# A change to a kernel

A Trainium2 kernel in Tile. Each change is traced through the code before it is run; then its result is given, and at the end why.

## The kernel

This version passes the check below. Parts that the changes do not touch are left out, as marked.

~~~python
from contextlib import ExitStack
import concourse.bass as bass
import concourse.tile as tile
from concourse import mybir
from concourse.masks import make_causal_mask, make_identity
from concourse._compat import with_exitstack
F32 = mybir.dt.float32
AF = mybir.ActivationFunctionType
ALU = mybir.AluOpType
AX = mybir.AxisListType
PSUM = bass.MemoryType.PSUM
P = 128
SIZES = (4,) * 8
NH = 16
DK = 16
MASKED = -1e30
LN_EPS = 1e-5
@with_exitstack
def decoder_layer(ctx: ExitStack, tc: tile.TileContext, a: dict, out: bass.AP):
    nc = tc.nc
    x, cx = a["x"], a["ctx_1024"]
    B, S, D = x.shape
    SK = cx.shape[1]
    NE, NS, _ = a["L0_ffn_slot_embeds"].shape
    HID = a["L0_ffn_w1"].shape[2]
    ND = D // P
    NHC = HID // P
    NG = len(SIZES)
    assert sum(SIZES) == B
    FIRST = [sum(SIZES[:g]) for g in range(NG)]
    WHERE = [(g, b) for g in range(NG) for b in range(SIZES[g])]
    GM = max(SIZES)
    NTM = GM * S
    HPC = P // DK
    HG = 4
    NQ = 4
    KC = [(k, min(P, SK - k)) for k in range(0, SK, P)]
    NKF = SK // P
    QUADS = [(c, r) for c in range(ND) for r in range(2)]
    NXP = 3
    QB, QN = 32, S // 4
    SQ = 4 * QB
    NKB = -(-SK // P)
    def pool(name, bufs, **kw):
        return ctx.enter_context(tc.tile_pool(name=name, bufs=bufs, **kw))
# ... lines 46 to 55 left out
    wpool = pool("expw", 1)
    ltp = pool("ltp", NE // 2)
    ep = pool("ep", 2)
    wk = pool("wk", 2)
    COL, PIPE, HOP, LOAD = 0.00084, 0.25, 0.15, 1.28
    pe = {"t": 0.0, "slow": 1.25}
    waiting = {e: [] for e in ("DVE", "ACT", "POOL", "SP")}
    idle_from = {"DVE": 0.0, "ACT": 8.0, "POOL": 6.0, "SP": 0.0}
    tables = {"now": None, "gelus": 0}
    class Buf:
        def __init__(self, make=None, prev=None, before=(), ap=None, root=None, psum=False):
            self.make, self.prev, self.before, self.ap, self.root = make, prev, before, ap, root
            self.psum = psum
            self.writes, self.uses = [], []
        def get(self):
            if self.root is not None:
                return self.root.get()
            if self.ap is None:
                assert self.prev is None or self.prev.ap is not None
                self.ap = self.make()
            return self.ap
        def may(self):
            r = self.root or self
            return r.ap is not None or r.prev is None or r.prev.ap is not None
        def part(self):
            return Buf(root=self, before=self.before)
        def used(self, by):
            self.uses.append(by)
            if self.root is not None:
                self.root.uses.append(by)
        def written(self, by):
            self.writes.append(by)
            if self.root is not None:
                self.root.writes.append(by)
            self.used(by)
        def again(self):
            return Buf(ap=self.ap, before=self.uses)
    class Ring:
        def __init__(self, pool_, shape, name, bufs, psum=False):
            self.pool, self.shape, self.name, self.bufs = pool_, shape, name, bufs
            self.psum, self.past = psum, []
        def tile(self, name):
            return self.pool.tile(self.shape, F32, tag=self.name, name=name, bufs=self.bufs)
        def due(self, n=1):
            k = len(self.past) - self.bufs
            return [u for i in range(n) if 0 <= k + i < len(self.past) for u in self.past[k + i].uses]
        def new(self, name=None):
            k = len(self.past) - self.bufs
            b = Buf(
                make=lambda: self.tile(name or self.name), prev=self.past[-1] if self.past else None,
                before=self.past[k].uses if k >= 0 else (), psum=self.psum,
            )
            self.past.append(b)
            return b
    class Kept(Ring):
        def __init__(self, tiles, psum=False):
            Ring.__init__(self, None, None, None, len(tiles), psum)
            self.tiles, self.first = tiles, []
        def new(self, name=None):
            k = len(self.past)
            before = self.past[k - self.bufs].uses if k >= self.bufs else self.first
            self.past.append(Buf(ap=self.tiles[k % self.bufs], before=before, psum=self.psum))
            return self.past[-1]
    class Job:
        def __init__(self, dur, lag, emit, deps, writes, table, prio):
            self.dur, self.lag, self.emit, self.deps = dur, lag, emit, deps
            self.writes, self.table, self.prio = writes, table, prio
            self.end = self.ready = None
        def when(self):
            if self.ready is None:
                t = ends(self.deps + [u for b in self.writes for u in b.before])
                if t is None or not all(b.may() for b in self.writes):
                    return None
                self.ready = t + HOP
            return self.ready
    def ends(items):
        t = 0.0
        for i in items:
            e = i if isinstance(i, float) else i.end
            if e is None:
                return None
            t = max(t, e)
        return t
    def job(engine, dur, emit, reads=(), writes=(), table=None, prio=1, lag=None):
        deps = []
        for b in reads:
            if b.psum and not b.writes:
                b.written(pe["t"] + PIPE)
            deps += b.writes
        for b in writes:
            deps += b.uses
        j = Job(dur, dur if lag is None else lag, emit, deps, writes, table, prio)
        for b in reads:
            b.used(j)
        for b in writes:
            b.written(j)
        waiting[engine].append(j)
        return j
    def vec(dur, emit, reads, writes, **kw):
        return job("DVE", dur, emit, reads, writes, **kw)
    def act(dur, emit, reads, writes, **kw):
        return job("ACT", dur, emit, reads, writes, **kw)
    def gps(dur, emit, reads, writes, **kw):
        return job("POOL", dur, emit, reads, writes, **kw)
    def choice(engine):
        best = None
        for k, j in enumerate(waiting[engine]):
            w = j.when()
            if w is None or (j.table == "exp" and 0 < tables["gelus"] < NHC):
                continue
            s = max(idle_from[engine], w, 0.0)
            switch = LOAD if j.table and j.table != tables["now"] else 0.0
            key = (s + switch, j.prio, k)
            if best is None or key < best[0]:
                best = key, s, switch, j
        return best
    def run():
        while True:
            found = [(c[1], e, c) for e in waiting if (c := choice(e)) is not None]
            if not found:
                return None
            s, e, (_, _, switch, j) = min(found, key=lambda f: f[0])
# ... lines 178 to 180 left out
            j.emit()
            if j.table:
                tables["now"] = j.table
            if j.prio < 0:
                tables["gelus"] -= 1
            idle_from[e] = s + switch + j.dur
            j.end = s + switch + j.lag
    def advance(*times):
        nxt = run()
        ahead = [t for t in (*times, nxt) if t is not None and t > pe["t"]]
        assert ahead, "nothing left that could go on"
        pe["t"] = min(ahead)
    def hold(items, fill=None):
        while True:
            run()
            t = ends(items)
            if t is not None and (t == 0.0 or t + HOP <= pe["t"]):
                return
            if fill is None or not fill():
                advance(None if t is None else t + HOP)
    def spend(cols, passes, share):
        pe["t"] += passes * (COL * cols / share + (0.012 if share > 1 else 0.0)) * pe["slow"]
    def size(ap):
        n = 1
        for d in ap.shape[1:]:
            n *= d
        return n
    def matmul(out, lhsT, rhs, share=1, **kw):
        nc.tensor.matmul(out, lhsT=lhsT, rhs=rhs, **kw)
        spend(max(size(rhs), size(lhsT) if share == 1 else 0), 2, share)
    def transpose(out, in_, identity):
        nc.tensor.transpose(out, in_, identity)
        spend(size(identity), 1, 1)
    class Banks(Ring):
        def __init__(self, pools, past=()):
            Ring.__init__(self, None, None, None, 2 * len(pools), psum=True)
            self.pools, self.past = pools, list(past)
        def tile(self, name):
            p, tag = self.pools[(len(self.past) - 1) % len(self.pools)]
            return p.tile([P, 512], F32, tag=tag, name=name)
    rings = {
        "small": Banks([(ps_m, "mm"), (ps_b, "big")]), "big": None,
        "pairs": Kept(
            [ps_s.tile([P, 2, 512], F32, tag=f"sc{i}", name=f"sc{i}") for i in range(2)], psum=True
        ),
    }
    def bank(name, ring="small", fill=None):
        hold(rings[ring].due(), fill)
        b = rings[ring].new(name)
        b.get()
        return b
    class Need:
        def __init__(self, *reads, banks=1, pairs=0, exps=None, when=None, t=0.0):
            self.reads, self.banks, self.pairs = reads, banks, pairs
            self.exps, self.when, self.t = exps, when, t
        def time(self):
            items = [w for b in self.reads for w in b.writes]
            if self.banks:
                items += rings["small"].due(self.banks)
            if self.pairs:
                items += rings["pairs"].due(self.pairs)
            t = ends(items)
            return None if t is None else max(t + HOP, self.t)
    def free(when):
        return Need(banks=0, when=when)
    class Steps:
        def __init__(self, it):
            self.it, self.need, self.result = it, Need(banks=0), None
        def blocked(self):
            return self.it is None or (self.need.when is not None and not self.need.when())
        def time(self):
            return None if self.blocked() else self.need.time()
        def fits(self):
            t = self.time()
            return t is not None and t <= pe["t"]
        def step(self):
            reads = self.need.reads
            try:
                self.need = next(self.it)
            except StopIteration as end:
                self.it, self.result = None, end.value
            for b in reads:
                b.used(pe["t"])
    def drive(goal, *streams):
        while goal.it:
            run()
            ready = [s for s in streams if s.fits()]
            if ready:
                ready[0].step()
            else:
                advance(*(s.time() for s in streams))
        return goal.result
    ident = const.tile([P, P], F32, name="ident")
    make_identity(nc, ident)
    mhalf = const.tile([P, NE], F32, name="mhalf")
    nc.gpsimd.memset(mhalf, -0.5)
    NB1 = NE * NHC
    NROW = NB1 + 4 * ND
    gg = const.tile([P, ND], F32, name="gg")
    BQ, BK, NGM, SGM = NB1, NB1 + ND, NB1 + 2 * ND, NB1 + 3 * ND
    half = const.tile([P, 2], F32, name="half")
    qhalf = const.tile([P, 2], F32, name="qhalf")
    bvB = const.tile([P, D], F32, name="bvB")
    boB = const.tile([P, D], F32, name="boB")
    rope = const.tile([P, 2, 2, S], F32, name="rope")
    causal = const.tile([S, S], F32, name="causal")
    ones = const.tile([S, P], F32, name="ones")
    def fixed(shape, name):
        return Buf(ap=const.tile(shape, F32, name=name))
    cols = fixed([P, NROW], "cols")
    snT = fixed([P, ND, NE * NS], "snT")
    vpad = const.tile([P, len(KC), NH, 32], F32, name="vpad")
    vals = [Buf(ap=vpad[:, i]) for i in range(len(KC))]
    spad = fixed([S, NH, 32], "spad")
    wT = {}
    raws = {}
    def ring(pool_, shape, name, bufs):
        return Ring(pool_, shape, name, bufs)
    R = {
# ... lines 300 to 314 left out
        "kT": ring(two, [P, ND, SK], "kT", 2), "xqT": Kept(
            [const.tile([P, ND, 2, SQ], F32, name=f"xqT{i}") for i in range(2)]
# ... lines 317 to 331 left out
    spare = const.tile([1, 1], F32, name="spare")
    def warm(table):
        if tables["now"] != table:
            f = AF.Exp if table == "exp" else AF.Gelu
            act(0.2, lambda: nc.scalar.activation(spare, mhalf[:1, :1], f), [], [], table=table, prio=2)
    def padded(t):
        return t.rearrange("k (m r) (u d) -> k m (r u) d", r=2, d=DK)[:, :, 0::3, :]
    def pairs(t):
        return t.rearrange("k (m r d) -> k m r d", r=2, d=DK)
    def load_raw(nm, at):
        raw = R["hT"].new(f"raw{nm}")
        v = raw.get().rearrange("p (c d) -> p c d", c=ND)
        nc.scalar.dma_start(out=v, in_=a[f"L0_attn_{nm}"].rearrange("(c p) d -> p c d", p=P))
        raw.written(at)
        raws[nm] = raw
    def turn_raw(nm):
        raw = raws.pop(nm)
        v = raw.get().rearrange("p (c d) -> p c d", c=ND)
        ps = bank(f"ps{nm}")
        pv = ps.get().rearrange("p (c o) -> p c o", c=ND)
        for oc in range(ND):
            for dc in range(ND):
                transpose(
                    pv[:, dc, oc * P : (oc + 1) * P], v[:, oc, dc * P : (dc + 1) * P], ident
                )
        wT[nm] = fixed([P, ND, D], f"wT{nm}")
        vec(0.69, lambda: nc.vector.tensor_copy(wT[nm].ap, pv), [ps], [wT[nm]], prio=0)
    def load_constants():
        load_raw("Wk", 5.5)
        load_raw("Wq", 8.0)
        nc.scalar.dma_start(out=rope, in_=a["rope"].rearrange("p (m f) n -> p m f n", f=2))
        load_raw("Wv", 11.0)
        load_raw("Wo", 12.5)
        rows = Buf(ap=one.tile([P, P], F32, name="rows"))
        for r0, src in (
            (BQ, a["L0_xattn_bq"].rearrange("(c p) -> c p", p=P)),
            (BK, a["L0_xattn_bk"].rearrange("(c p) -> c p", p=P)),
            (0, a["L0_ffn_b1"].rearrange("e (c p) -> (e c) p", p=P)),
            (NGM, a["L0_ffn_norm_gamma"].rearrange("(c p) -> c p", p=P)),
            (SGM, a["L0_ffn_slot_norm_gamma"].rearrange("(c p) -> c p", p=P)),
        ):
            nc.scalar.dma_start(out=rows.ap[r0 : r0 + src.shape[0], :], in_=src)
        rows.written(14.0)
        for k, nm in enumerate(("Wk", "Wq", "Wv", "Wo")):
            w = wT["x" + nm] = fixed([P, ND, D], f"xw{nm}")
            nc.scalar.dma_start(
                out=w.ap, in_=a[f"L0_xattn_{nm}"].rearrange("(c p) o -> p c o", p=P)
            )
            w.written(15.5 + 1.5 * k)
        nc.scalar.dma_start(out=bvB, in_=a["L0_xattn_bv"].partition_broadcast(P))
        nc.scalar.dma_start(out=boB, in_=a["L0_xattn_bo"].partition_broadcast(P))
        se = Buf(ap=wpool.tile([P, NE, D], F32, tag="w1", name="se"))
        nc.scalar.dma_start(out=se.ap, in_=a["L0_ffn_slot_embeds"].rearrange("e s d -> s e d"))
        se.written(26.0)
        return rows, se
    def make_constants():
        hmask = stat.tile([P, HPC], F32, name="hmask", bufs=1)
        nc.gpsimd.memset(hmask, 1.0)
        for base, cm, step in ((0, 1, -DK), (DK - 1, -1, DK)):
            nc.gpsimd.affine_select(
                out=hmask, in_=hmask, compare_op=ALU.is_ge, fill=0.0,
                base=base, pattern=[[step, HPC]], channel_multiplier=cm,
            )
        make_causal_mask(nc, causal, mask_val=MASKED)
        nc.gpsimd.memset(ones, 1.0)
        def halves():
            nc.vector.tensor_reduce(
                half, hmask.rearrange("p (g r) -> p r g", r=2), axis=AX.X, op=ALU.add
            )
            nc.vector.tensor_scalar(qhalf, half, float(DK) ** -0.5, None, ALU.mult)
        vec(0.4, halves, [], [], prio=3)
        gps(1.5, lambda: nc.gpsimd.memset(spad.ap, 0.0), [], [spad], prio=3)
        for i in range(2):
            sc = rings["pairs"].tiles[i]
            zeros = vec(0.1, lambda sc=sc: nc.vector.memset(sc, 0.0), [], [], prio=3)
            rings["pairs"].first.append(zeros)
            zeros = gps(
                0.6, lambda i=i: nc.gpsimd.memset(R["xqT"].tiles[i], 0.0), [], [], prio=3
            )
            R["xqT"].first.append(zeros)
        gps(4.0, lambda: nc.gpsimd.memset(vpad, 0.0), [], vals, prio=3)
    def turn_rows(rows):
        ps = bank("ps_cols")
        transpose(ps.get()[:, :NROW], rows.ap[:NROW], ident[:NROW, :NROW])
        def take():
            nc.vector.tensor_copy(cols.ap, ps.get()[:, :NROW])
            nc.vector.tensor_tensor(
                gg, cols.ap[:, NGM : NGM + ND], cols.ap[:, SGM : SGM + ND], ALU.mult
            )
        vec(0.35, take, [ps], [cols], prio=0)
    def slots(se):
        n2 = Buf(ap=stat.tile([P, NE], F32, name="n2", bufs=1))
        rn = Buf(ap=stat.tile([P, NE], F32, name="rn", bufs=1))
        for e in range(NE):
            sq = R["xpT"].new("sq")
            act(
                0.55,
                lambda e=e, sq=sq: nc.scalar.activation(
                    sq.get().rearrange("p r c h u -> p (r c h u)")[:, :D], se.ap[:, e, :], AF.Square, accum_out=n2.ap[:, e : e + 1]
                ),
                [se], [sq, n2], prio=3,
            )
        vec(0.15, lambda: nc.vector.tensor_scalar(n2.ap, n2.ap, 1e-24, None, ALU.max), [n2], [n2], prio=3)
        gps(0.57, lambda: nc.gpsimd.tensor_tensor(rn.ap, n2.ap, mhalf[:, :NE], ALU.pow), [n2], [rn])
        parts = []
        for e in range(NE):
            parts.append(Buf(ap=se.ap, before=se.uses))
            vec(
                0.3,
                lambda e=e: nc.vector.tensor_scalar(
                    se.ap[:, e, :], se.ap[:, e, :], rn.ap[:, e : e + 1], float(D) ** 0.5,
                    ALU.mult, ALU.mult,
                ),
                [rn], [parts[e]], prio=3,
            )
        for dc in range(ND):
            for e0 in range(0, NE, 4):
                yield Need(*parts[e0 : e0 + 4], cols)
                ps = bank("ps_sn")
                for e in range(e0, e0 + 4):
                    transpose(
                        ps.get()[:, (e - e0) * NS : (e - e0 + 1) * NS],
                        se.ap[:, e, dc * P : (dc + 1) * P],
                        ident,
                    )
                vec(
                    0.75,
                    lambda ps=ps, dc=dc, e0=e0: nc.vector.tensor_scalar(
                        snT.ap[:, dc, e0 * NS : (e0 + 4) * NS], ps.get(), gg[:, dc : dc + 1], None,
# ... lines 461 to 465 left out
    def load_x(g, lag=9.0):
        if g < NG and g not in xs:
            t = xs[g] = R["x"].new("x")
            n, f = SIZES[g], FIRST[g]
            j = job(
                "SP", 0.4,
                lambda: nc.sync.dma_start(
                    out=t.get()[:, :n], in_=x[f : f + n].rearrange("b n d -> n b d")
                ),
                [], [t], lag=lag,
            )
            for i in range(n):
                r = res[f + i] = t.part()
                r.writes.append(j)
                r.uses.append(j)
    def residual(b):
        g, i = WHERE[b]
        return xs[g].get()[:, i, :]
# ... lines 484 to 498 left out
    def transposed(xh, at, write, dst):
        ps = bank("ps_xhT")
        for dc in range(ND):
            transpose(
                ps.get()[:, dc * S : (dc + 1) * S], at()[:, dc * P : (dc + 1) * P], ident[:S, :S]
            )
        act(
            0.32,
            lambda: nc.scalar.copy(
                write(), ps.get()[:, : ND * S].rearrange("p (c n) -> p c n", c=ND)
            ),
            [ps], [dst], prio=0,
        )
    def turned(b, then=None):
        mv, rstd = layer_stats(b)
        xh = R["xh"].new()
# ... lines 515 to 527 left out
    def widened(rinv, heads, dur, n=S):
        wide = R["wide"].new()
        vec(
            dur,
            lambda: nc.vector.tensor_copy(
                wide.get()[:n, :heads], rinv.get().unsqueeze(2).to_broadcast([n, heads, DK])
            ),
            [rinv], [wide], prio=0,
        )
        return wide
    def spread(wide, heads, m=S):
        n = heads * DK // P
        w = wide.get()[:m, :heads].rearrange("n h d -> n (h d)")
        ps = bank("ps_rb")
        for c in range(n):
            transpose(ps.get()[:, c * m : (c + 1) * m], w[:, c * P : (c + 1) * P], ident[:m, :m])
        rb = R["rb"].new()
        act(
            0.15 + 0.09 * n,
            lambda: nc.scalar.copy(rb.get()[:, : n * m], ps.get()[:, : n * m]), [ps], [rb], prio=0,
        )
        return rb
    def project_out(b, oT, w):
        po = bank("ps_o")
        for dc in range(ND):
            matmul(
                po.get()[:S, :D], lhsT=oT.get()[:, dc, :], rhs=w.ap[:, dc, :],
                start=(dc == 0), stop=(dc == ND - 1),
            )
        vec(
            0.43,
            lambda: nc.vector.tensor_tensor(residual(b), po.get()[:S, :D], residual(b), ALU.add),
            [po, res[b]], [res[b]], prio=0,
        )
    SWAP = [i ^ 1 for i in range(32)]
    def rotation(xhT):
        ps = bank("ps_qk")
        for m, nm in enumerate(("Wq", "Wk")):
# ... lines 566 to 573 left out
        def by(v):
            return v.rearrange("p (m c n) -> p m c n", m=2, c=ND)
        def table(f):
            return rope[:, :, f, :].unsqueeze(2).to_broadcast([P, 2, ND, S])
        n = 2 * ND * S
        t, u, kT = R["ropet"].new(), R["ropeu"].new(), R["rotk"].new()
# ... lines 580 to 591 left out
        def keys_():
            for r in range(2):
                nc.scalar.activation(
                    kT.get()[:, :, r, :], by(t.get())[:, 1], AF.Copy, scale=half[:, r : r + 1]
                )
        act(0.9, keys_, [t], [kT])
        return t, kT
    def self_v(xhT):
        pv = bank("ps_v")
        for dc in range(ND):
            matmul(
                pv.get()[:S, :D], lhsT=xhT.get()[:, dc, :], rhs=wT["Wv"].ap[:, dc, :],
                start=(dc == 0), stop=(dc == ND - 1),
            )
        new = state["spad"] = state["spad"].again()
        act(0.38, lambda: nc.scalar.copy(padded(spad.ap), pairs(pv.get()[:S, :D])), [pv], [new], prio=0)
    def self_scores(t, kT):
        p = R["p"].new()
        sums, nmax, rinv = R["sums"].new(), R["nmax"].new(), R["rinv"].new()
        qT = t.get().rearrange("p (m c n) -> p m c n", m=2, c=ND)[:, 0]
        sc = [rings["pairs"].new("sc") for _ in range(2)]
# ... lines 613 to 710 left out
    def near(b, ahead):
        last = FIRST[state["group"] + 1] + SIZES[state["group"] + 1]
        return b < last + (ahead if state["group"] >= 0 else 1)
# ... lines 714 to 754 left out
    def load_ctx(b, lag=7.0):
        if b < B and b not in ctxs:
            t = ctxs[b] = R["ctx"].new()
            def emit():
                c_sb = t.get()
                nc.sync.dma_start(
                    out=c_sb[:, :NKF, :], in_=cx[b, : NKF * P].rearrange("(c p) d -> p c d", p=P)
                )
                if SK > NKF * P:
                    nc.sync.dma_start(out=c_sb[: SK - NKF * P, NKF, :], in_=cx[b, NKF * P :])
            job("SP", 0.8, emit, [], [t], lag=lag)
    def context(b):
        load_ctx(b)
        ct = ctxs[b]
        cT, kT = R["ctxT"].new(), R["kT"].new()
        cparts = []
        for dc in range(ND):
            yield Need(ct)
            ps = bank("ps_cT")
            for i, (k0, n) in enumerate(KC):
                transpose(
                    ps.get()[:, k0 : k0 + n], ct.get()[:n, i, dc * P : (dc + 1) * P], ident[:n, :n]
                )
            act(
                0.46,
                lambda ps=ps, dc=dc: nc.scalar.copy(cT.get()[:, dc, :], ps.get()[:, :SK]),
                [ps], [cT], prio=0,
            )
        yield free(None)
        load_ctx(b + 1)
        for oc in range(ND):
            yield Need(cT, wT["xWk"], when=lambda: state["columns"])
            ps = bank("ps_kT")
            for dc in range(ND):
                matmul(
                    ps.get()[:, :SK], lhsT=wT["xWk"].ap[:, dc, oc * P : (oc + 1) * P],
                    rhs=cT.get()[:, dc, :],
                    start=(dc == 0), stop=(dc == ND - 1),
                )
            act(
                0.57,
                lambda ps=ps, oc=oc: nc.scalar.activation(
                    kT.get()[:, oc, :], ps.get()[:, :SK], AF.Identity,
                    bias=cols.ap[:, BK + oc : BK + oc + 1],
                ),
                [ps, cols], [kT], prio=0,
            )
        return cT, kT
    def context_values(cT):
        for i, (k0, n) in enumerate(KC):
            yield Need(cT, wT["xWv"])
            ps = bank("ps_xv")
            for dc in range(ND):
                matmul(
                    ps.get()[:n, :D], lhsT=cT.get()[:, dc, k0 : k0 + n], rhs=wT["xWv"].ap[:, dc, :],
                    start=(dc == 0), stop=(dc == ND - 1),
                )
            vals[i] = vals[i].again()
            vec(
                0.43,
                lambda ps=ps, i=i, n=n: nc.vector.tensor_tensor(
                    padded(vpad[:n, i]), pairs(ps.get()[:n, :D]), pairs(bvB[:n]), ALU.add
                ),
                [ps], [vals[i]], prio=0,
            )
    def quarters(t):
        return t.rearrange("p (g i) -> p g i", i=QB)[:, :, :QN]
    def cross_q(xhT):
        qT = R["xqT"].new()
        ps = bank("ps_xq")
        for oc in range(ND):
            for dc in range(ND):
                matmul(
                    ps.get()[:, oc * S : (oc + 1) * S],
                    lhsT=wT["xWq"].ap[:, dc, oc * P : (oc + 1) * P], rhs=xhT.get()[:, dc, :],
                    start=(dc == 0), stop=(dc == ND - 1),
                )
        def scale():
            for oc in range(ND):
                for r in range(2):
                    nc.vector.tensor_scalar(
                        quarters(qT.get()[:, oc, r, :]),
                        ps.get()[:, oc * S : (oc + 1) * S].rearrange("p (g i) -> p g i", i=QN),
                        cols.ap[:, BQ + oc : BQ + oc + 1], qhalf[:, r : r + 1], ALU.add, ALU.mult,
                    )
        vec(1.2, scale, [ps, cols], [qT], prio=0)
        return qT
    def cross_scores(kT, qT, sums, c, r):
        t_, xpT = R["xt"].new(), R["xpT"].new()
        spots = [sums.part(), sums.part()]
        held = [None, None]
        def issue(ts):
            for t in ts:
                held[t] = rings["pairs"].new("xsc")
            for t in ts:
                for q in (2 * t, 2 * t + 1):
                    rows_ = slice(q * 32, (q + 1) * 32)
                    matmul(
                        held[t].get()[:, q % 2, :SK], lhsT=qT.get()[rows_, c, r, :],
                        rhs=kT.get()[rows_, c, :], share=2 * len(ts), start=True, stop=True,
                    )
            warm("exp")
            for t in ts:
                nm, sc = R["xnmax"].new(), held[t]
                vec(
                    0.92,
                    lambda nm=nm, sc=sc: nc.vector.tensor_reduce(
                        nm.get(), sc.get()[:, :, :SK], axis=AX.X, op=ALU.max, negate=True
                    ),
                    [sc], [nm], prio=0,
                )
                def exps(t=t, nm=nm, sc=sc):
                    for i in range(2):
                        q = 2 * t + i
                        nc.scalar.activation(
                            sc.get()[:, i, :SK], sc.get()[:, i, :SK], AF.Exp,
                            bias=nm.get()[:, i : i + 1],
                            accum_out=sums.get()[:, c, q, r : r + 1],
                        )
                e = sc.part()
                act(1.3, exps, [sc, nm], [e, spots[t]], table="exp", prio=0)
                def turn(t=t, sc=sc):
                    for i in range(2):
                        nc.vector.transpose(
                            t_.get()[:, :, :, 2 * t + i, :].rearrange("p j c u -> p c j u"),
                            sc.get()[:, i, : NKB * P].rearrange("p (c u j) -> p c j u", j=4, u=QB),
                        )
                vec(0.95, turn, [e], [t_], prio=0)
            if ts[-1] == 1:
                d = R["xd"].new()
                job(
                    "SP", 0.3,
                    lambda: nc.sync.dma_start(
                        out=d.get(), in_=t_.get().rearrange("p j c h u -> p (j c h u)")
                    ),
                    [t_], [d], lag=5.0,
                )
                job(
                    "SP", 0.3,
                    lambda: nc.sync.dma_start(
                        out=xpT.get().rearrange("p g c h u -> p g (c h u)"),
                        in_=d.get().rearrange("(g u) (j f) -> (u j) g f", u=QB, j=4),
                    ),
                    [d], [xpT], lag=5.0,
                )
        if state["group"] < 0:
            for t in range(2):
                yield Need(kT, qT, banks=0, pairs=1, exps=(1.2, 4.0))
                issue((t,))
        else:
            yield Need(kT, qT, banks=0, pairs=2, exps=(1.4, 4.6))
            issue((0, 1))
        return xpT
    def cross_values(c, halves, rb, xoT):
        av = bank("ps_xav")
        for r, xpT in enumerate(halves):
            for ci, (k0, n) in enumerate(KC):
                for q in range(NQ):
                    matmul(
                        av.get()[q * 32 : (q + 1) * 32, :S].rearrange("p (g i) -> p g i", i=QN),
                        lhsT=vpad[:n, ci, c * HPC + 2 * q + r, :],
                        rhs=xpT.get()[:n, :, ci, q, :QN],
                        share=NQ, start=(r == 0 and ci == 0), stop=(r == 1 and ci == len(KC) - 1),
                    )
        vec(
            0.26,
            lambda: nc.vector.tensor_tensor(
                xoT.get()[:, c, :].rearrange("p (g i) -> p g i", i=QN),
                av.get()[:, :S].rearrange("p (g i) -> p g i", i=QN), quarters(rb.get()[:, :SQ]),
                ALU.mult,
            ),
            [av, rb], [xoT], prio=0,
        )
    queries, keys, scored, summed, given, queried = {}, {}, {}, {}, set(), set()
    def cross_queries():
        for b in range(B):
            yield free(lambda: near(b, 1) and b in selfed and b < 2 + len(queried))
            def bias(b=b):
                gps(
                    0.73,
                    lambda: nc.gpsimd.tensor_tensor(residual(b), residual(b), boB[:S], ALU.add),
                    [res[b]], [res[b]],
                )
            xhT = yield from turned(b, bias)
            yield Need(xhT, wT["xWq"], cols)
            queries[b] = cross_q(xhT)
    def cross_context():
        for b in range(B):
            yield free(lambda: near(b, 1))
            cT, keys[b] = yield from context(b)
            yield free(lambda: state["valued"] >= b - 1)
            yield from context_values(cT)
            given.add(b)
    def cross_softmax():
        for b in range(B):
            for i, (c, r) in enumerate(QUADS):
                n = b * len(QUADS) + i
                yield free(lambda: b in queries and b in keys and state["turned"] > n - NXP)
                if i == 0:
                    summed[b] = R["xsums"].new()
                scored[n] = yield from cross_scores(keys[b], queries[b], summed[b], c, r)
            queried.add(b)
    def cross_attention(b):
        xoT = R["xoT"].new()
        halves = []
        for i, (c, r) in enumerate(QUADS):
            n = b * len(QUADS) + i
            yield free(lambda: n in scored)
            halves.append(scored.pop(n))
            if r == 1:
                rinv = R["xrinv"].new()
                vec(
                    0.2,
                    lambda c=c, rinv=rinv: nc.vector.reciprocal(
                        rinv.get(), summed[b].get()[:, c].rearrange("n q r -> n (q r)")
                    ),
                    [summed[b]], [rinv], prio=0,
                )
                wide = widened(rinv, HPC, 0.23, SQ)
                yield Need(wide)
                rb = spread(wide, HPC, SQ)
                yield free(lambda: b in given)
                yield Need(*halves, *vals)
                cross_values(c, halves, rb, xoT)
                state["turned"] = n + 1
                halves = []
        state["valued"] = b
        yield Need(xoT, wT["xWo"])
        project_out(b, xoT, wT["xWo"])
        state["crossed"] = b
    def load_first(e):
        w1 = wpool.tile([P, ND, HID], F32, tag="w1", name="w1")
        nc.sync.dma_start(out=w1, in_=a["L0_ffn_w1"][e].rearrange("(c p) h -> p c h", p=P))
        return w1
    def load_second(e):
        w2 = wpool.tile([P, NHC, D], F32, tag="w2", name="w2")
        nc.sync.dma_start(out=w2, in_=a["L0_ffn_w2"][e].rearrange("(c p) d -> p c d", p=P))
        b2 = wpool.tile([P, D], F32, tag="b2", name="b2", bufs=2)
        nc.sync.dma_start(out=b2, in_=a["L0_ffn_b2"][e].partition_broadcast(P))
        return w2, b2
    class Group:
        def __init__(self, g):
            self.nb, self.nt = SIZES[g], SIZES[g] * S
            self.xn, self.xnT, self.mx = R["xn"].new(), R["xnT"].new(), R["mx"].new()
            self.xns = [self.xn.part() for _ in range(self.nb)]
        def logits(self):
            self.lt = [R["lt"].new() for _ in range(NE // 2)]
    groups = {}
    def tokens(k, i, b):
# ... lines 1004 to 1033 left out
    def crossing():
        for b in range(B):
            g, i = WHERE[b]
            yield free(lambda: g <= state["group"] + 1)
            if i == 0:
                groups[g] = Group(g)
            yield from cross_attention(b)
            tokens(groups[g], i, b)
            turning.append((groups[g], i))
    def prepare(g):
        nb, nt = SIZES[g], SIZES[g] * S
        nm, cs, diag = R["cnm"].new(), R["cs"].new(), R["diag"].new()
        for b0 in range(0, nb, 2):
            m = min(2, nb - b0)
# ... lines 1048 to 1117 left out
        k.ci = R["cinv"].new()
# ... lines 1119 to 1122 left out
        ps = bank("ps_nm")
# ... lines 1124 to 1135 left out
        def lg():
            return lt.get()[:, e % 2, :nt]
# ... lines 1138 to 1205 left out
    def run_expert(g, e, nxt, w, slT, cT, between, fill):
# ... lines 1207 to 1209 left out
        hT = []
        tables["gelus"] = NHC
        if not any(j.table for j in waiting["ACT"]):
            warm("gelu")
        hold(slT.writes, fill(True))
        for hc in range(NHC):
            ph_ = bank("ph", "big", fill(True))
            for dc in range(ND):
# ... lines 1218 to 1222 left out
                if dc + 1 < ND:
                    between(True)
            h = R["hT"].new()
            act(
                0.69,
                lambda h=h, ph_=ph_, hc=hc: nc.scalar.activation(
                    h.get()[:, :n], ph_.get()[:, :n], AF.Gelu,
                    bias=cols.ap[:, e * NHC + hc : e * NHC + hc + 1],
                ),
                [ph_], [h], table="gelu", prio=-1,
            )
            hT.append(h)
            between(True)
        slT.used(pe["t"])
        if nxt is not None:
            state["w1"] = load_first(nxt[1])
        for b0 in range(0, k.nb, 2):
            m = min(2, k.nb - b0)
            po = bank("pe", "big", fill(False))
            for i in range(m):
                sl = slice((b0 + i) * NS, (b0 + i + 1) * NS)
                for hc in range(NHC):
                    if b0 + i == 0:
                        hold(hT[hc].writes, fill(False))
                    matmul(
                        po.get()[:, i * D : (i + 1) * D], lhsT=hT[hc].get()[:, sl], rhs=w2[:, hc, :],
                        start=(hc == 0), stop=(hc == NHC - 1),
                    )
                    if b0 + i == k.nb - 1:
                        hT[hc].used(pe["t"])
                    between(False)
            eo = R["eo"].new()
            vec(
                0.69,
                lambda eo=eo, po=po, m=m: nc.vector.tensor_tensor(
                    eo.get()[:, :m], po.get().rearrange("p (i d) -> p i d", i=2)[:, :m],
                    b2.unsqueeze(1).to_broadcast([P, m, D]), ALU.add,
                ),
                [po], [eo], prio=0,
            )
            def combine(b0=b0, m=m, eo=eo):
                ps = bank("py")
                py = ps.get().rearrange("n (i d) -> n i d", i=2)
                for i in range(m):
                    matmul(
                        py[:S, i, :], lhsT=cT.get()[:, (b0 + i) * S : (b0 + i + 1) * S],
                        rhs=eo.get()[:, i, :], start=True, stop=True,
                    )
                eo.used(pe["t"])
                cT.used(pe["t"])
                done = []
                for i in range(m):
                    b = b0 + i
                    r = res[FIRST[g] + b]
                    vec(
                        0.48,
                        lambda b=b, i=i: nc.vector.scalar_tensor_tensor(
                            xs[g].get()[:, b, :], py[:S, i, :], k.ci.get()[:, b : b + 1],
                            xs[g].get()[:, b, :], ALU.mult, ALU.add,
                        ),
                        [ps, k.ci, r], [r], prio=0,
                    )
                    done.append(r)
                if e == NE - 1:
                    f = FIRST[g] + b0
                    job(
                        "SP", 0.4,
                        lambda: nc.sync.dma_start(
                            out=out[f : f + m].rearrange("b n d -> n b d"),
                            in_=xs[g].get()[:, b0 : b0 + m],
                        ),
                        done, [], lag=4.0,
                    )
            flush(fill(False))
            if e == 0 and b0 == 0:
                load_x(g + 2)
            late.append((eo.writes + cT.writes, combine))
    def flush(fill=None):
        while late:
            items, combine = late.pop(0)
            hold(items, fill)
            combine()
    state = {"group": -1, "valued": -1, "crossed": -1, "turned": 0, "routed": NE, "columns": False, "spad": spad}
    load_x(0, 4.5)
    rows, se = load_constants()
    make_constants()
    load_ctx(0, 9.0)
    load_x(1, 14.0)
    state["slots"] = Steps(slots(se))
    streams = [
        Steps(it)
        for it in (
            self_attention(rows), cross_softmax(), crossing(), cross_queries(), cross_context()
        )
    ]
    steps = Steps(prepare(0))
    first = {}
    job("SP", 1.0, lambda: first.update(w=(load_first(0), *load_second(0))), [], [], lag=8.0).deps.append(80.0)
    def order():
        return (*streams[:2], steps, *streams[2:])
    drive(steps, *order(), state["slots"])
    past = rings["small"].past
    if len(past) % 2:
        bank("ps_even").written(pe["t"])
    rings["small"], rings["big"] = Banks([(ps_m, "mm")], past[0::2]), Banks([(ps_b, "big")], past[1::2])
    pe["slow"] = 1.0
    routing = Steps(route(groups[0], 0))
    ready = drive(routing, routing)
    w = first["w"]
    todo = [(g, e) for g in range(NG) for e in range(NE)]
    for i, (g, e) in enumerate(todo):
        if e == 0:
            state["routed"], state["group"] = 0, min(g, NG - 2)
            steps = Steps(prepare(g + 1) if g + 1 < NG else iter(()))
        nxt = todo[i + 1] if i + 1 < len(todo) else None
        col = COL * SIZES[g] * NS * 2
        left = {True: ND * NHC, False: NHC * SIZES[g]}
        routing = None
        def clear(exps, layer):
            if exps is None:
                return True
            if layer:
                return left[True] * col + 1 <= exps[0]
            return left[False] * 2 * COL * D + 2 >= exps[1] - 2
        def able(layer):
            return [s for s in order() if s.it and clear(s.need.exps, layer)]
        def filler(layer):
            def fill():
                for s in able(layer):
                    if s.fits():
                        s.step()
                        return True
                return False
            return fill
        def between(layer):
# ... lines 1358 to 1360 left out
            if late:
                t = ends(late[0][0] + rings["small"].due())
                if t is not None and t + HOP <= pe["t"]:
                    late.pop(0)[1]()
            if not layer and nxt is not None:
                if routing is None and left[False] <= NHC * SIZES[g] - 4:
                    if nxt[1] == 0 and steps.it and left[False] <= NHC * SIZES[g] // 2:
                        drive(steps, *order())
                    if nxt[1] > 0 or not steps.it:
                        routing = Steps(route(groups[nxt[0]], nxt[1]))
                        routing.step()
                        state["routed"] = nxt[1]
                elif routing and routing.it and routing.fits():
                    routing.step()
            limit = pe["t"] + 0.6
            for s in order():
                while pe["t"] < limit and s.fits() and clear(s.need.exps, layer):
                    s.step()
                    run()
        run_expert(g, e, nxt, w, *ready, between, filler)
        if nxt is not None:
            ready = drive(routing, routing, *order())
            w = (state["w1"], *load_second(nxt[1]))
    flush()
    while (nxt := run()) is not None:
        pe["t"] = nxt
    assert not any(waiting.values())
_INS = [
    "x", "ctx_1024",
# ... lines 1390 to 1395 left out
_OUTS = [((32, 100, 256), "float32")]
def _rope_table(n):
    import numpy as np
    half = DK // 2
    freq = np.float32(10000.0) ** (-np.arange(half, dtype=np.float32) * np.float32(2.0) / np.float32(DK))
    ang = np.arange(n).astype(np.float32)[:, None] * freq[None, :]
    row = np.arange(P) % DK
    cos = np.cos(ang).T[row // 2]
    sin = np.sin(ang).T[row // 2] * np.where(row % 2 == 0, -1.0, 1.0)[:, None].astype(np.float32)
    scale = np.float32(DK**-0.5)
    return np.ascontiguousarray(np.stack([cos * scale, sin * scale, cos, sin], axis=1).astype(np.float32))
def kernel(**inputs):
# ... lines 1408 to 1416 left out
    for name, v in given.items():
        arrays[f"in_{name}_dram"] = v
        aps[name] = nc.dram_tensor(
            f"in_{name}_dram", v.shape, _mybir.dt.from_np(v.dtype), kind="ExternalInput"
        ).ap()
    outs = [
        nc.dram_tensor(f"out_{i}_dram", s, _mybir.dt.from_np(_np.dtype(t)), kind="ExternalOutput").ap()
# ... lines 1424 to 1431 left out
~~~

## The check

Each version is built for the chip and then run in the instruction-level simulator with its race detector on. The run must end, and the outputs must be finite and agree with the reference within bounds. A version can fail by a data race, a semaphore race, a deadlock, NaN or inf, wrong values, a read of memory that it has not written, or a refusal by the build. The simulator fills memory that was never written with NaN and refuses most reads of bytes that still belong to an earlier tile. Tile gives a tile its slot at its first write; tiles of one tag take their slots in the order in which the code first writes them, while other ready work may be reordered; a deadlock over slots is found when the kernel is built.

## Change 1, to the kernel above

~~~diff
--- before.py
+++ after.py
@@ -124,7 +124,7 @@
         def when(self):
             if self.ready is None:
                 t = ends(self.deps + [u for b in self.writes for u in b.before])
-                if t is None or not all(b.may() for b in self.writes):
+                if t is None or not all(b.may() or b.prev in self.writes for b in self.writes):
                     return None
                 self.ready = t + HOP
             return self.ready
@@ -423,11 +423,11 @@
         n2 = Buf(ap=stat.tile([P, NE], F32, name="n2", bufs=1))
         rn = Buf(ap=stat.tile([P, NE], F32, name="rn", bufs=1))
         for e in range(NE):
-            sq = R["xpT"].new("sq")
+            sq = R["eo"].new("sq")
             act(
                 0.55,
                 lambda e=e, sq=sq: nc.scalar.activation(
-                    sq.get().rearrange("p r c h u -> p (r c h u)")[:, :D], se.ap[:, e, :], AF.Square, accum_out=n2.ap[:, e : e + 1]
+                    sq.get()[:, 0], se.ap[:, e, :], AF.Square, accum_out=n2.ap[:, e : e + 1]
                 ),
                 [se], [sq, n2], prio=3,
             )
@@ -839,8 +839,12 @@
                     )
         vec(1.2, scale, [ps, cols], [qT], prio=0)
         return qT
-    def cross_scores(kT, qT, sums, c, r):
-        t_, xpT = R["xt"].new(), R["xpT"].new()
+    def cross_scores(kT, qT, sums, c, r, early):
+        xpT = R["xpT"].new()
+        if early:
+            p = [R["hT"].new("p") for _ in range(NQ)]
+        else:
+            t_ = R["xt"].new()
         spots = [sums.part(), sums.part()]
         held = [None, None]
         def issue(ts):
@@ -866,11 +870,15 @@
                 def exps(t=t, nm=nm, sc=sc):
                     for i in range(2):
                         q = 2 * t + i
+                        to = p[q].get() if early else sc.get()[:, i]
                         nc.scalar.activation(
-                            sc.get()[:, i, :SK], sc.get()[:, i, :SK], AF.Exp,
+                            to[:, :SK], sc.get()[:, i, :SK], AF.Exp,
                             bias=nm.get()[:, i : i + 1],
                             accum_out=sums.get()[:, c, q, r : r + 1],
                         )
+                if early:
+                    act(1.3, exps, [sc, nm], [*p[2 * t : 2 * t + 2], spots[t]], table="exp", prio=0)
+                    continue
                 e = sc.part()
                 act(1.3, exps, [sc, nm], [e, spots[t]], table="exp", prio=0)
                 def turn(t=t, sc=sc):
@@ -880,7 +888,7 @@
                             sc.get()[:, i, : NKB * P].rearrange("p (c u j) -> p c j u", j=4, u=QB),
                         )
                 vec(0.95, turn, [e], [t_], prio=0)
-            if ts[-1] == 1:
+            if ts[-1] == 1 and not early:
                 d = R["xd"].new()
                 job(
                     "SP", 0.3,
@@ -904,7 +912,23 @@
         else:
             yield Need(kT, qT, banks=0, pairs=2, exps=(1.4, 4.6))
             issue((0, 1))
-        return xpT
+        return xpT, p if early else None
+    def cross_turn(xpT, p):
+        for ci, (k0, n) in enumerate(KC):
+            yield Need(*p)
+            ps = bank("ps_xpT")
+            for q in range(NQ):
+                transpose(ps.get()[:n, q * SQ : (q + 1) * SQ], p[q].get()[:, k0 : k0 + n], ident)
+            mine = xpT.part()
+            f = nc.scalar.copy if ci == 1 else nc.vector.tensor_copy
+            job(
+                "ACT" if ci == 1 else "DVE", 0.49 if ci == 1 else 0.57,
+                lambda f=f, ps=ps, n=n, ci=ci: f(
+                    xpT.get()[:n, :, ci, :, :QN],
+                    ps.get()[:n].rearrange("k (h g u) -> k g h u", h=NQ, u=QB)[:, :, :, :QN],
+                ),
+                [ps], [mine], prio=0,
+            )
     def cross_values(c, halves, rb, xoT):
         av = bank("ps_xav")
         for r, xpT in enumerate(halves):
@@ -949,10 +973,13 @@
         for b in range(B):
             for i, (c, r) in enumerate(QUADS):
                 n = b * len(QUADS) + i
-                yield free(lambda: b in queries and b in keys and state["turned"] > n - NXP)
+                yield free(
+                    lambda: b in queries and b in keys and state["turned"] > n - NXP
+                    and (b >= SIZES[0] or state["flipped"] > n - 2)
+                )
                 if i == 0:
                     summed[b] = R["xsums"].new()
-                scored[n] = yield from cross_scores(keys[b], queries[b], summed[b], c, r)
+                scored[n] = yield from cross_scores(keys[b], queries[b], summed[b], c, r, b < SIZES[0])
             queried.add(b)
     def cross_attention(b):
         xoT = R["xoT"].new()
@@ -960,7 +987,11 @@
         for i, (c, r) in enumerate(QUADS):
             n = b * len(QUADS) + i
             yield free(lambda: n in scored)
-            halves.append(scored.pop(n))
+            xpT, p = scored.pop(n)
+            if p is not None:
+                yield from cross_turn(xpT, p)
+                state["flipped"] = n + 1
+            halves.append(xpT)
             if r == 1:
                 rinv = R["xrinv"].new()
                 vec(
@@ -1302,7 +1333,7 @@
             items, combine = late.pop(0)
             hold(items, fill)
             combine()
-    state = {"group": -1, "valued": -1, "crossed": -1, "turned": 0, "routed": NE, "columns": False, "spad": spad}
+    state = {"group": -1, "valued": -1, "crossed": -1, "turned": 0, "flipped": 0, "routed": NE, "columns": False, "spad": spad}
     load_x(0, 4.5)
     rows, se = load_constants()
     make_constants()
~~~

### Trace

1. The hunks, in order.
 - `Job.when` also accepts a write whose `b.prev` is in the same job's `writes`.
 - `slots`: the `sq` scratch moves from ring `xpT` to ring `eo`, and the output view becomes `sq.get()[:, 0]`.
 - `cross_scores` gains `early`. It then takes four `hT` tiles `p` and no `xt` tile.
 - `exps` writes `p[q]` when early. The job writes `p[2t:2t+2]` and `spots[t]`, and `continue` skips the vector turn.
 - The two DMA jobs through `xd` are skipped when early.
 - `cross_scores` returns a pair. The new `cross_turn` transposes on the tensor engine through a small bank and copies into `xpT`.
 - `cross_softmax` gates on `flipped`. `cross_attention` unpacks the pair and sets `flipped`. `state` gains the key.

2. The `when` change. Do two new tiles of one ring in one job come into being in order? For t=0 the writes are p[0], p[1], `spots[0]`. `p[1].may()` is false, since p[0].ap is None, but p[1].prev is p[0], which is in the list. p[0] itself must still pass `may()`. `exps` runs i=0 then i=1, so `p[0].get()` precedes `p[1].get()`, and the assertion in `get` holds. For t=1, p[2].prev is p[1], which is not in that list, so that job waits until t=0 has been emitted. A part has `prev` None, and None is never in `writes`, so parts behave as before. Creation order and first-write order agree.

3. The `sq` move. Does the shape fit? `eo.get()[:, :m]` receives `[P, m, D]` with m up to 2, and `eo.get()[:, i, :]` is a D-wide operand, so `[:, 0]` is [P, 256], equal to `se.ap[:, e, :]`. It is F32 in SBUF, which ScalarE may write. The eight tiles chain through `prev`, and each job writes the shared `n2`, so they are emitted in order. Nothing reads `sq`. Later `eo` tiles come in `run_expert`, and `snT` comes from these squares. This closes.

4. Size of a `p` tile. `load_raw` views an `hT` tile as `p (c d)` with c=2 and fills it with 256-wide rows, so it holds 512 floats. SK is at most 512, since a score pair is `[P, 2, 512]` and `ps_kT` takes `[:, :SK]` of one bank. `to[:, :SK]` fits. No ring is enlarged in the diff.

5. Who writes the bytes that `cross_turn` reads? `p[q].get()[:, k0:k0+n]` covers columns below SK on 128 partitions. `qT` has SQ=128 columns, and its padding is zeroed in `xqT` by `make_constants`, so the matmul writes 128 partitions. `exps` writes `to[:, :SK]` on all of them. Padded query rows give exp(0), which is finite. The four q are covered by t=0 (q 0,1) and t=1 (q 2,3).

6. Layout. The transpose puts keys k0.. on partitions and padded query row g*32+u at column q*128+g*32+u. The view `k (h g u) -> k g h u` with h=4, u=32 gives g=4, and after `[:, :, :, :QN]` the shape is [n,4,4,25]. The destination `xpT[:n, :, ci, :, :QN]` is also [n,4,4,25]. `cross_values` reads `xpT[:n, :, ci, q, :QN]`: key, g, u for head q. The old path used key = c*128+u*4+j on partition (u j), with dimensions g, c, h, query, so the meaning is identical. The copies skip padding columns and rows beyond n, and the reader skips exactly the same. No unwritten byte is read.

7. Legality. `transpose(out [n,128], in_ [128,n], ident [128,128])` writes F32 to PSUM, 4*128*4 = 2048 bytes, one bank. The four transposes accumulate nothing: a cleared `has_written` bit leaves data alone, as the Trainium skill's PSUM page says. The copies have one PSUM source and an SBUF destination with three free dimensions, on VectorE, or on ScalarE for ci=1. `rope` broadcasts already use three free dimensions.

8. Slots of `hT`: can a `p` tile be asked for before the old tile's last reader is issued? The raws take indices 0..3. The count of buffers is in the left-out lines. `run_expert` keeps all NHC `h` tiles live before the second product, so it is at least NHC. `se` [P, NE, 256] shares tag `w1` with [P, 2, HID], but that does not fix HID, so NHC is not printed; a HID of 1024 would make it 8. The gate `flipped > n - 2` allows two quads, which is 8 tiles. Quad 0 uses 4..7, quad 1 uses 8..11, quad 2 uses 12..15. With 8 slots, quad 2 takes the slots of 4..7, and flipped must be at least 1, so quad 0's transposes are issued. Quad 15 needs flipped at least 14, so quad 13 is done. The gate looks sized for 8. With fewer slots, quad 1 could wait for quad 0's unissued transposes; this remains the open number.

9. The raws. `raws.pop` happens in `turn_raw`, and its callers are left out. Quad 0 needs `queries[0]`, which needs 0 in `selfed`, hence a self-attention output. That needs all four turned weights, so raw reads are issued before any `p`.

10. Progress of the streams. n=0 and n=1 pass (0 > -2, 0 > -1). n=2 waits for the turn of quad 0, which only needs `scored[0]`. n=3 also needs turned > 0, that is quads 0 and 1 valued, which need `given`. `context_values(0)` waits only for valued >= -1. For b=1 it waits for valued >= 0, set at the end of b=0. No cycle. At b=4 the gate drops `flipped`; n=16 needs turned > 13, so at most quads 14 and 15 are outstanding, and they are already scored. The DMA job for xpT 16 waits through `may()` for xpT 15, which the crossing stream makes.

11. `xpT` with NXP=3: quad n's tile replaces quad n-3's. `turned > n - 3` puts the reading matmuls of n-3 ahead in issue. `mine = xpT.part()` registers writes on the root at once, so `Need(*halves, *vals)` waits for all chunk copies, and Tile tracks the actual accesses.

12. Score pairs. When early, `exps` reads `sc` and registers through `b.used(j)`, so the next `pairs` tile waits for it in the model and by tile tracking. These jobs leave the columns beyond SK untouched: matmuls write `:SK`, and `exps` no longer writes `sc`. Late quads still find written bytes up to NKB*P.

13. Names. `t_` is unbound when early, but only `turn` and the skipped DMAs use it. `p` is unbound otherwise, and all its uses are conditional. `return xpT, p if early else None` is a pair, and `scored.pop(n)` unpacks a pair in every case. Early quads end before `prepare(0)` can finish, so no `p` is live when `run_expert` takes `hT`.

14. Weighing. No certain fault was found. The riskiest access is the reuse of `hT` slots by `p`, closed by `state["flipped"] > n - 2` provided the ring has 8 slots. If it had fewer, a slot deadlock would come first. The forecast is a pass.

Verdict before the run: it passes the check (chance of passing: 84 in 100).

### Result

The version passed the check. It also gave the right result on a Trainium2 chip.

## Why change 1 passed

A near version deadlocked:

~~~text
DeadlockException: Deadlock detected!
Tile p_1603 (needed by I-1604, InstActivation from kernel.py::874) is waiting for a slot of tag 'hT' of pool 'wk' (bufs=8); all of that tag's slots are held by p_1529, p_1532, p_1546, p_1548, p_1568, p_1570, p_1574, p_1576.
If the tiles on a line above must be live at the same time, raise bufs= for their tag or give some of them another tag.
  line 1453, in kernel: with _tile.TileContext(nc) as tc:
~~~

From that version to this one:

~~~diff
--- before.py
+++ after.py
@@ -974,5 +974,8 @@
             for i, (c, r) in enumerate(QUADS):
                 n = b * len(QUADS) + i
-                yield free(lambda: b in queries and b in keys and state["turned"] > n - NXP)
+                yield free(
+                    lambda: b in queries and b in keys and state["turned"] > n - NXP
+                    and (b >= SIZES[0] or state["flipped"] > n - 2)
+                )
                 if i == 0:
                     summed[b] = R["xsums"].new()
@@ -988,4 +991,5 @@
             if p is not None:
                 yield from cross_turn(xpT, p)
+                state["flipped"] = n + 1
             halves.append(xpT)
             if r == 1:
@@ -1330,5 +1334,5 @@
             hold(items, fill)
             combine()
-    state = {"group": -1, "valued": -1, "crossed": -1, "turned": 0, "routed": NE, "columns": False, "spad": spad}
+    state = {"group": -1, "valued": -1, "crossed": -1, "turned": 0, "flipped": 0, "routed": NE, "columns": False, "spad": spad}
     load_x(0, 4.5)
     rows, se = load_constants()
~~~

The place most likely to break was slot reuse in the `hT` ring. Each early quad takes four tiles with `p = [R["hT"].new("p") for _ in range(NQ)]`, and their last readers, the transposes in `cross_turn`, are issued by another stream. The kernel's own model cannot protect them: `before=self.past[k].uses` holds only uses already recorded, so unissued transposes are missing from it.

In the near version the only distance limit was `state["turned"] > n - NXP`. With `turned` at 0 and NXP 3, it admits quads 0, 1 and 2, or 12 tiles. Its message shows `bufs=8`, eight slots held by `p` tiles, and a ninth, `p_1603`, needed by the activation I-1604. Likely the eight belong to two quads whose transposes came later in the code; the message does not name the quads.

The added `state["flipped"] > n - 2` makes quad n wait until quad n-2 is flipped. `state["flipped"] = n + 1` is set only after `cross_turn` has issued every transpose of its quad. Thus at most quads n-1 and n hold tiles, 2 * 4 = 8, and the readers of the reused slots precede the new writes in the code. The deciding rule comes from the message and the stated slot behaviour: a tag's first writes keep code order, so a slot's last reader must not have to wait for a write that waits for that slot, or for work held behind that write.

The trace in hindsight. The forecast was right. Step 8 decided it: it counted four tiles per quad, two quads outstanding, and quad 2 reusing the slots of quad 0. Step 8 left the number of slots open, with 8 as a guess; `bufs=8` settles it, because the ring itself does not differ between the two versions. Step 9 rested on the left-out callers of `turn_raw`, and step 13 on the left-out `prepare` for early quads ending before `run_expert` takes `hT`. The pass shows that neither caused a failure in this run. Step 8 placed the danger in a smaller ring; the near run shows that the same danger exists at 8 slots without the `flipped` gate.

To carry over. When tiles move to a shared ring and their last readers are issued by another stream, count the tiles that the producer's gate allows before those readers are issued, and compare with `bufs`. Check also that the flag in the gate is set after the last reader is issued.
